# A change to a kernel

A Trainium2 kernel in raw Bass. Each change is traced through the code before it is run; then its result is given, and at the end why.

## The inputs

The reference program's inputs, by name, type and shape:

~~~text
x: float32 [12500, 64]
src: int32 [412500]
dst: int32 [412500]
edge_weight1: float32 [412500, 1]
L0_gnn_W1: float32 [64, 64]
L0_gnn_b1: float32 [64]
L0_gnn_W2: float32 [64, 64]
L0_gnn_b2: float32 [64]
L1_gnn_eW1: float32 [129, 128]
L1_gnn_eb1: float32 [128]
L1_gnn_eW2: float32 [128, 128]
L1_gnn_eb2: float32 [128]
L1_gnn_nW1: float32 [192, 128]
L1_gnn_nb1: float32 [128]
L1_gnn_nW2: float32 [128, 64]
L1_gnn_nb2: float32 [64]
~~~

## The kernel

This version passes the check below. Parts that the changes do not touch are left out, as marked.

~~~python
import concourse.bass as bass
from concourse import mybir
from contextlib import ExitStack
import math
N_NODES = 12500
N_EDGES = 412500
P = 128
NB = 100
ROWS = NB * P
TI = 3224
LAST = N_EDGES - 127 * TI
PAD = 98 * P
EP = TI * P
ND = 99
NBK = 98
F = 64
HID = 128
NCH = 49
# ... lines 19 to 28 left out
BLK = 98
# ... lines 30 to 34 left out
SLB = 84
SLD = 72
XC = P - SLB
XP = 64
AT_D = NCH * SLB
AT_X = AT_D + 2 * SLD
SLOTS = 4608
# ... lines 42 to 48 stand in the diff
def gnn_kernel(nc, x, src, dst, ew, W1, b1, W2, b2, eW1, eb1, eW2, eb2, nW1, nb1, nW2, nb2, out):
# ... lines 50 to 55 stand in the diff
    ACT = mybir.ActivationFunctionType
    AX = mybir.AxisListType.X
    DS = bass.ds
    root = ExitStack()
    with root:
        def sem(name):
            return root.enter_context(nc.semaphore(name))
        s_mark = sem("s_mark")
        def wait_here(e, s, v):
            e.wait_ge(s, v)
            e.sem_inc(s_mark, 1)
        def hinted(e, a, b):
            return nc.Fori(a, b, engines=bass.OrderedEngineSet([e.engine]), hint_back_edge=True)
        def past(e, s, v):
            if not isinstance(v, int) or v > 0:
                e.wait_ge(s, v)
        def sbt(ctx, name, shape, dt):
            return ctx.enter_context(nc.sbuf_tensor(name, shape, dt))
        def pst(ctx, name, dt=fp32, n=None):
            return ctx.enter_context(nc.psum_tensor(name, [P, n or (512 if dt == fp32 else 1024)], dt))
# ... lines 76 to 79 left out
        rec = dram("rec", (NBK, RECS, 2), fp32)
# ... lines 81 to 94 left out
        T3bf = ACC[:, 0:BLK * W3 // 2].bitcast(bf16)
        T3b = T3bf.rearrange("p (b f) -> p b f", f=W3)
        idn = sbt(root, "idn", [P, P], fp32)
        iota = sbt(root, "iota", [P, P], fp32)
        iof1 = sbt(root, "iof1", [P, P], fp32)
        idb = sbt(root, "idb", [P, P], bf16)
        iot1 = sbt(root, "iot1", [P, 256], bf16)
        cinv = {"d": sbt(root, "cinv_d", [P, NB], fp32), "s": sbt(root, "cinv_s", [P, NB], fp32)}
        eps = sbt(root, "eps", [P, 1], fp32)
        offi = sbt(root, "offi", [P, NCH + 1], i32)
# ... lines 105 to 117 stand in the diff
        selfc = sbt(root, "selfc", [P, 2 * NCH], fp32)
        s_w = sem("s_w")
        sm = {n: sbt(root, f"ln_{n}", [P, NB], fp32) for n in ("m", "v")}
        class Norm:
            def __init__(self, name):
                self.steps, self.root, self.n = sem(f"n_{name}"), sem(f"r_{name}"), 0
            def vector(self, e, X, sq, to=None):
# ... lines 125 to 134 left out
                e.wait_ge(self.root, 1)
# ... lines 136 to 138 left out
            def scalar(self, e):
                e.wait_ge(self.steps, 5)
                e.activation(sm["m"][:, :], sm["v"][:, :], ACT.Sqrt, bias=eps[:, 0:1], scale=1.0 / F).then_inc(self.root, 1)
# ... lines 142 to 173 left out
        class Linear:
            def __init__(self, name):
                self.turned, self.copied, self.made, self.out = (sem(f"{name}_{k}") for k in ("t", "tc", "m", "o"))
# ... lines 177 to 229 left out
        s_ld, s_fill, s_c, s_pc = sem("s_ld"), sem("s_fill"), sem("s_c"), sem("s_pc")
        s_k, s_km = sem("s_k"), sem("s_km")
        st = ExitStack()
        with st:
# ... lines 234 to 242 left out
            part = sbt(st, "part", [P, NCH + 1], fp32)
# ... lines 244 to 248 left out
            with nc.Block() as block:
# ... lines 250 to 267 left out
                def _(e):
# ... lines 269 to 292 left out
                    e.tensor_scalar(ta, E["d"][:, 0:TI], 8, None, ALU.arith_shift_right).then_inc(s_k, 1)
                    e.wait_ge(s_k, 1)
                    e.scalar_tensor_tensor(kk, ta, 128.0, kk, ALU.mult, ALU.add).then_inc(s_c, 1)
# ... lines 296 to 311 left out
                def _(e):
                    e.iota(iota[:, :], pattern=[[1, P]], base=0, channel_multiplier=0,
                           allow_small_or_imprecise_dtypes=True).then_inc(s_fill, 1)
# ... lines 315 to 319 left out
                    e.affine_select(out=idn[:, :], in_=idn[:, :], compare_op=ALU.not_equal, fill=1.0, base=0,
                                    pattern=[[-1, P]], channel_multiplier=1).then_inc(s_fill, 1)
# ... lines 322 to 355 left out
        with tz:
# ... lines 357 to 359 left out
            with lx:
                X = sbt(lx, "X0", [P, NB, F], fp32)
                l_x, l_s = sem("l_x"), sem("l_s")
# ... lines 363 to 385 left out
            with p1:
# ... lines 387 to 392 left out
                vi = sbt(p1, "vi", [P, P], i32)
                sli = sbt(p1, "sli", [P, P], i32)
                dli = sbt(p1, "dli", [P, P], i32)
# ... lines 396 to 402 stand in the diff
                w3 = sbt(p1, "w3", [P, 3, P], bf16)
                OU = [sbt(p1, f"OU{n}", [P, 2, 3 * P], bf16) for n in range(5)]
                ld = sbt(p1, "ld", [P, 3, TC], fp32)
# ... lines 406 to 429 left out
                c_init, v_key, v_oh, v_rk, v_lh, v_sb, v_ld = (sem(f"c_{n}") for n in ("init", "key", "oh", "rk", "lh", "sb", "ld"))
                v_un, v_dg, v_ep, v_mx, v_gs, p_r, p_s, p_u, p_h = (sem(f"c_{n}") for n in ("un", "dg", "ep", "mx", "gs", "pr", "ps", "pu", "ph"))
                a_c, a_u, a_h, d_ld = (sem(f"c_{n}") for n in ("ac", "au", "ah", "dld"))
                a_of, a_w, v_f, p_tr, d_bk = (sem(f"c_{n}") for n in ("aof", "aw", "vf", "ptr", "dbk"))
# ... lines 434 to 438 left out
                d_st = [sem(f"c_dst{n}") for n in range(NSLOT)]
# ... lines 440 to 447 left out
                with nc.Block() as block:
                    @block.gpsimd
                    def _(e):
# ... lines 451 to 457 left out
                        e.affine_select(out=Ui[:, :], in_=Ui[:, :], compare_op=ALU.is_ge, fill=0.0, base=0,
                                        pattern=[[1, P]], channel_multiplier=-1)
                        e.affine_select(out=last[:, :], in_=last[:, :], compare_op=ALU.not_equal, fill=1.0, base=-(P - 1),
                                        pattern=[[0, P]], channel_multiplier=1).then_inc(c_init, 1)
                        def onehots(i, g):
                            if isinstance(i, int):
                                e.wait_ge(v_key, i * 2 + 3)
                                past(e, p_s, i * NGR + (g + 1 - NGR))
                            else:
                                wait_here(e, v_key, i * 2 + 3)
# ... lines 468 to 479 left out
                    def _(e):
                        reg = e.alloc_register("chunk_at")
                        def load(c):
                            e.load([reg], offi[0:1, DS(c, 1)])
                            o = e.snap(reg, min_val=0, max_val=EP - CAP)
                            e.dma_start(ld[:, :, :], pay[:, DS(o, CAP)].rearrange("c (p t) -> p c t", t=TC)).then_inc(d_ld, 16)
                        def turn(i, rank, unit):
                            if rank:
                                e.wait_ge(v_ld, i + 1)
                                load(i + 1)
                            if unit:
                                c = i - 1
                                rows(c)
                                for n in range(NPC):
                                    b = RB[n % NSLOT]
                                    e.wait_ge(a_u, c * NU + (1 + PIECE * (n + 1)))
                                    e.dma_start(adj[n][DS(c, 1), :, :].rearrange("a p w -> p (a w)"),
                                                b[:, 0, :, :].rearrange("p u w -> p (u w)").bitcast(bf16)).then_inc(d_st[n % NSLOT], 16)
                                    for h in range(2):
                                        e.dma_start(adjT[h][n * PIECE:(n + 1) * PIECE, :, DS(c, 1), :].rearrange("u p a w -> p u (a w)"),
                                                    b[halves[h], 1, :, :].bitcast(bf16)).then_inc(d_st[n % NSLOT], 16)
                        def rows(c):
                            e.wait_ge(a_w, c * NAW + 4)
                            e.dma_start(bk[:, :, DS(c * SLB, SLB)], sdr[0:BLK, :, 0:SLB]).then_inc(d_bk, 16)
# ... lines 504 to 517 stand in the diff
                        with hinted(e, 2, NCH) as i:
                            turn(i, True, True)
                        turn(NCH, False, True)
                        for n in range(NSLOT):
# ... lines 522 to 528 stand in the diff
                            v = i * NGR + g
                            b = R[g % 2]
                            e.wait_ge(v_oh, v + 1)
                            past(e, v_rk, v - 1)
                            past(e, a_c, v if g else v - 1)
# ... lines 534 to 597 left out
                        def step(i, u, before):
                            counts(i, u)
                            if u == 0 and before:
                                sums(i - 2, 47)
                                sums(i - 2, 48)
                            if u == 1 and before:
                                sums(i - 2, 49)
                                selves(i - 2)
                            if u >= 4:
                                sums(i - 1, u - 3)
                        def turn(i, rank, unit, tail, before):
                            for g in range(NGR):
                                k, us = units(i, g, unit, tail)
                                if rank:
                                    if g + 1 < NGR:
                                        ranks(i, g + 1)
                                    else:
                                        ranks(i + 1, 0)
                                for u in us[:2]:
                                    step(k, u, before)
                                if unit and g == 0:
                                    buckets(i - 1, NGR - 1)
                                if unit and g == 1:
                                    turned(i - 1)
                                if rank and g >= 2:
                                    buckets(i, g - 1)
                                for u in us[2:]:
                                    step(k, u, before)
                                if rank and g == 1:
                                    buckets(i, 0)
# ... lines 628 to 641 left out
                    def _(e):
# ... lines 643 to 650 left out
                        def record(c):
# ... lines 652 to 655 left out
                            e.activation(rct[0:BLK, :, :].rearrange("p j v -> p v j"),
                                         S[0:BLK, 0:2 * P].rearrange("p (v n) -> p v n", n=P)[:, :, SLB:P], ACT.Copy).then_inc(a_w, 1)
# ... lines 658 to 685 left out
                        def turn(i, rank, unit, tail, before):
                            for g in range(NGR):
                                k, us = units(i, g, unit, tail)
                                if rank:
                                    if g + 1 < NGR:
                                        count(i, g + 1)
                                    else:
                                        count(i + 1, 0)
                                    widen(i, g)
                                if unit and g == 1:
                                    targets(i - 1)
                                for n, u in enumerate(us):
                                    if unit and g == 0 and n == 2:
                                        record(i - 1)
                                    keep(k, u)
                                    if u == 1 and before:
                                        result(k - 2)
                                if unit and g == 0 and not us:
                                    record(i - 1)
# ... lines 705 to 710 left out
                            turn(j * 2 + 2, True, True, True, True)
                        turn(NCH, False, True, True, True)
                        turn(NCH + 1, False, False, True, True)
# ... lines 714 to 720 stand in the diff
                        e.sem_inc(v_key, 1)
                        e.memset(mg[:, :], 0.0).then_inc(v_gs, 1)
                        e.memset(E3[:, :, 3 * F:W3], 1.0)
                        def keys(i):
                            e.wait_ge(d_ld, i * 16 + 16)
                            e.wait_ge(v_key, i * 2 + 2)
                            past(e, v_oh, i * NGR)
                            e.tensor_scalar(kd[:, :], ld[:, 0, :], ddc[:, 0:1], None, ALU.subtract).then_inc(v_key, 1)
                            e.wait_ge(v_key, i * 2 + 3)
                            e.tensor_scalar(ddc[:, :], ddc[:, :], 128.0, None, ALU.add).then_inc(v_key, 1)
# ... lines 731 to 759 left out
                        def filled(i):
# ... lines 761 to 767 left out
                            e.tensor_scalar(sli[0:K, :], vi[0:K, :], 8, None, ALU.arith_shift_right).then_inc(v_f, 1)
# ... lines 769 to 777 left out
                        def parts(i):
                            e.wait_ge(a_w, i * NAW + 2)
                            e.tensor_tensor(wr[0:KEYS, :], wf[0:KEYS, :], w3[0:KEYS, 0, :], ALU.subtract).then_inc(v_f, 1)
# ... lines 781 to 783 left out
                            e.tensor_tensor(w3[0:KEYS, 2, :], wr[0:KEYS, :], w3[0:KEYS, 1, :], ALU.subtract).then_inc(v_f, 1)
# ... lines 785 to 800 left out
                        def diagonal(i):
# ... lines 802 to 807 left out
                            e.tensor_copy(TD[:, :], T3af[:, DS(c * (2 * W3), 2 * W3)]).then_inc(v_dg, 1)
# ... lines 809 to 842 left out
                        def step(i, u, before):
                            unit(i, u)
                            if u == 30:
                                counted(i - 1, 0)
                            if u == 5 and before:
                                counted(i - 2, 1)
                            if before and 6 <= u < 6 + EPI:
                                finish(i - 2, u - 6)
                            if u == 25:
                                diagonal(i)
                        def turn(i, rank, unit_, tail, before):
                            for g in range(NGR):
                                k, us = units(i, g, unit_, tail)
                                if rank and g == NGR - 4:
                                    keys(i + 1)
                                for u in us[:2]:
                                    step(k, u, before)
                                if rank:
                                    ranks(i, g)
                                early = 4 if g == 1 else 3
                                for u in us[2:early]:
                                    step(k, u, before)
                                if unit_ and g == 1:
                                    sorted_(i - 1)
                                if rank:
                                    if g == 0:
                                        payload(i)
                                    places(i, g)
                                if unit_ and g == 0:
                                    filled(i - 1)
                                if unit_ and g == 2:
                                    parts(i - 1)
                                for u in us[early:]:
                                    step(k, u, before)
# ... lines 877 to 892 left out
                        e.tensor_reduce(eq[:, 0:1], mx[:, 0:BLK], AX, ALU.max).then_inc(v_key, 1)
                        e.tensor_reduce(eq[:, 1:2], mg[:, 1:NU], AX, ALU.max).then_inc(v_key, 1)
                        e.tensor_reduce(mxd[:, :], mx[:, BLK:KEYS], AX, ALU.max).then_inc(v_key, 1)
                        e.wait_ge(v_key, nm + 3)
                        e.tensor_scalar(eq[:, 0:1], eq[:, 0:1], P + 0.5, None, ALU.is_ge).then_inc(v_key, 1)
                        e.tensor_scalar(eq[:, 1:2], eq[:, 1:2], MOST, None, ALU.is_ge).then_inc(v_key, 1)
                        e.tensor_scalar(mxd[:, :], mxd[:, :], SLD + 0.5, None, ALU.is_ge).then_inc(v_key, 1)
                        e.wait_ge(v_key, nm + 6)
                        e.tensor_tensor(flag[:, :], flag[:, :], eq[:, 0:1], ALU.add).then_inc(v_key, 1)
                        e.wait_ge(v_key, nm + 7)
                        e.tensor_tensor(flag[:, :], flag[:, :], eq[:, 1:2], ALU.add).then_inc(v_key, 1)
                        e.wait_ge(v_key, nm + 8)
                        e.tensor_tensor(flag[:, :], flag[:, :], mxd[:, :], ALU.add).then_inc(v_key, 1)
                        e.tensor_tensor(mxr[:, :], mxr[:, :], lim[:, :], ALU.is_gt).then_inc(v_key, 1)
                        e.wait_ge(v_key, nm + 10)
                        e.tensor_reduce(mxd[:, :], mxr[:, :], AX, ALU.max).then_inc(v_key, 1)
                        e.wait_ge(v_key, nm + 11)
                        e.tensor_tensor(flag[:, :], flag[:, :], mxd[:, :], ALU.add).then_inc(v_key, 1)
            fv = ExitStack()
            with fv:
                pv = pst(fv, "pv")
                with nc.Block() as block:
                    @block.tensor
                    def _(e):
                        e.wait_ge(v_key, nm + 12)
                        e.matmul(pv[:, 0:1], lhsT=onef[:, :], rhs=flag[:, :], start=True, stop=True).then_inc(c_init, 1)
                    @block.vector
                    def _(e):
                        e.wait_ge(c_init, 4)
                        e.tensor_scalar(flagi[:, :], pv[:, 0:1], 0.5, None, ALU.is_ge)
                        e.tensor_scalar(flagj[:, 0:1], pv[:, 0:1], 0.5, None, ALU.is_ge)
                        e.tensor_scalar(flagj[:, 1:2], pv[:, 0:1], 0.5, None, ALU.is_lt)
            hx = ExitStack()
            with hx:
                RG = sbt(hx, "RG", [P, NPC, PW], fp8)
                H2 = sbt(hx, "H2", [P, NB, F], fp32)
                zero = sbt(hx, "zeroh", [P, 2 * W3], bf16)
                DG = [sbt(hx, f"DGh{n}", [P, 2, P], bf16) for n in range(2)]
                TD = [sbt(hx, f"TDh{n}", [P, 2 * W3], bf16) for n in range(2)]
                scc = [sbt(hx, f"scch{n}", [P, 2], fp32) for n in range(2)]
                raw = sbt(hx, "rawh", [P, 2, W3], fp32)
# ... lines 934 to 943 stand in the diff
                    return [(halves[h], adj[n][DS(i, 1), halves[h], :].rearrange("a p w -> p (a w)")) for h in range(2)]
                def backward(i, n):
# ... lines 946 to 989 stand in the diff
                    h_v = sem(f"h_v{name}")
                    r = int(name)
                    b_g, b_p, b_l = r * NCH, r * NCH * NPC, r * NCH * 32
                    cx = ExitStack()
                    with cx:
                        ps = [pst(cx, f"hp{name}{n}") for n in range(2)]
                        with nc.Block() as block:
                            @block.sync
                            def _(e):
                                def turn(i):
                                    for n in range(NPC):
                                        past(e, h_p, i * NPC + (b_p + n + 1 - NPC))
# ... lines 1002 to 1017 stand in the diff
                                    e.wait_ge(h_e, i + (b_g + 1))
                                    e.matmul(ps[b][:, 0:2 * W], lhsT=ones[:, :], rhs=zero[:, 0:2 * W], start=True, stop=True)
                                    for n in range(NPC):
                                        wait_here(e, h_l[n], i * 32 + (b_l + 32))
                                        for k_ in range(2 * PIECE):
                                            for h in range(2):
                                                ins = e.matmul(ps[b][:, h * W:(h + 1) * W], lhsT=RG[:, n, k_ * 256 + h * P:k_ * 256 + (h + 1) * P],
                                                               rhs=tin3[:, n * 2 * PIECE + k_, 0:W], start=False, stop=True, skip_group_check=True)
                                        ins.then_inc(h_p, 1)
                                    e.wait_ge(h_d, i + (b_g + 1))
                                    for h in range(2):
                                        ins = e.matmul(ps[b][:, h * W:(h + 1) * W], lhsT=DG[b][:, h, :], rhs=TD[b][:, h * W3:h * W3 + W],
                                                       start=False, stop=True, skip_group_check=True)
                                    ins.then_inc(h_g, 1)
# ... lines 1032 to 1037 left out
                            def _(e):
# ... lines 1039 to 1059 left out
                                def finish(i, b):
# ... lines 1061 to 1066 left out
                                    if count:
                                        did(e.tensor_scalar(eq[:, :], raw[:, :, 3 * F], 1.0, None, ALU.max), i)
                                        did(e.reciprocal(eq[:, :], eq[:, :]), i)
                                        did(e.tensor_copy(cinv[k][:, DS(c * 2, 2)], eq[:, :]), i)
                                    else:
                                        did(e.tensor_copy(eq[:, :], cinv[k][:, DS(c * 2, 2)]), i)
                                    q = eq[:, :].unsqueeze(2).to_broadcast([P, 2, F])
                                    if parts is None:
                                        did(e.tensor_tensor(H2[:, DS(c * 2, 2), :], et[:, :, :], q, ALU.mult), i)
                                    else:
                                        did(e.tensor_tensor(et[:, :, :], et[:, :, :], q, ALU.mult), i)
                                        split3(lambda ins: did(ins, i), e, E3, et[:, :, :], et[:, :, :])
# ... lines 1079 to 1100 stand in the diff
                    @block.vector
                    def _(e):
                        nf = [6]
                        def link(ins):
# ... lines 1105 to 1107 left out
                        v = acc64[:, 0:BLK, :]
                        link(e.tensor_scalar(v, v, 0.0, None, ALU.max))
                        split3(link, e, T3a, v, H2[:, 0:BLK, :])
# ... lines 1111 to 1113 left out
        X = sbt(root, "X", [P, NB, F], fp32)
        WB = sbt(root, "WB", [P, HID], bf16)
        wb3 = sbt(root, "wb3", [P, 3, HID], bf16)
        wbr = sbt(root, "wbr", [P, 2, HID], fp32)
        s_wb = sem("s_wb")
        vx = ExitStack()
        with vx:
            xci = sbt(vx, "xci", [P, NX], i32)
            xsi = sbt(vx, "xsi", [P, NX], i32)
            xti = sbt(vx, "xti", [P, NX], i32)
# ... lines 1124 to 1129 stand in the diff
            with nc.Block() as block:
                @block.sync
                def _(e):
                    e.wait_ge(l_s, 13)
                    load_x(e, X, l_x)
# ... lines 1135 to 1149 stand in the diff
                    e.memset(WB[:, :], 0.0)
                    e.memset(X[:, :, :], 0.0).then_inc(l_s, 1)
                    nw = 13
# ... lines 1153 to 1158 left out
                    link(e.tensor_tensor(wbr[:, 0, :], nW["w1b"][:, :], wb3[:, 0, :], ALU.subtract))
                    link(e.tensor_copy(wb3[:, 1, :], wbr[:, 0, :]))
                    link(e.tensor_tensor(wbr[:, 1, :], wbr[:, 0, :], wb3[:, 1, :], ALU.subtract))
# ... lines 1162 to 1165 left out
                    nx = 0
                    def step(ins):
                        nonlocal nx
# ... lines 1169 to 1186 stand in the diff
                    step(e.tensor_scalar(flagj[:, 1:2], xov[:, 1:2], 0.5, None, ALU.is_lt))
        def taken(e):
            return e.value_load(flagi[0:1, 0:1], min_val=0, max_val=1)
        gx = ExitStack()
        with gx:
            g_bar, g_ld, g_st, g_v = sem("g_bar"), sem("g_ld"), sem("g_st"), sem("g_v")
            q_i, q_b, q_t, q_e, q_m, q_a = v_oh, v_rk, v_lh, v_un, p_r, p_s
            q_g, q_o, q_w = ([sem(f"g_{n}{m}") for m in range(8)] for n in "gow")
            gE = {k: sbt(gx, f"gE_{k}", [P, TI], i32) for k in "sd"}
# ... lines 1196 to 1219 left out
            with nc.Block() as block:
# ... lines 1221 to 1277 left out
                def _(e):
                    with e.If(taken(e)):
# ... lines 1280 to 1284 left out
                        for n in range(4):
                            if n == 0:
                                e.dma_start(gs[:, :], src[0:16].rearrange("(a n) -> a n", a=1)).then_inc(q_w[7], 16)
                            with e.Fori(0, G8) as j:
                                for m in range(8):
                                    wait_here(e, q_i, j * 24 + (3 * m + 3))
                                    e.indirect_dma_start(gG[:, 0:F], None, gt_h, bass.IndirectOffsetOnAxis(ap=gi[:, 0:1], axis=0)).then_inc(q_g[m], 16)
                                    e.indirect_dma_start(gA[:, :], None, gt_acc, bass.IndirectOffsetOnAxis(ap=go[:, 0:1], axis=0)).then_inc(q_o[m], 16)
                                    wait_here(e, q_a, j * 8 + (m + 1))
                                    e.indirect_dma_start(gt_acc, bass.IndirectOffsetOnAxis(ap=go[:, 0:1], axis=0), gA[:, :], None).then_inc(q_w[m], 16)
# ... lines 1295 to 1330 left out
                def _(e):
                    with e.If(taken(e)):
# ... lines 1333 to 1349 left out
                        for n, (fr, to) in enumerate(HOPS):
                            with e.Fori(0, G8) as j:
                                for m in range(8):
                                    e.wait_ge(q_w[m - 1], j * 16 + (n * G8 * 16 + 16))
                                    e.tensor_copy(gi[:, :], gE[fr][:, DS(j * 8 + m, 1)]).then_inc(q_i, 1)
                                    e.tensor_copy(go[:, :], gE[to][:, DS(j * 8 + m, 1)]).then_inc(q_i, 1)
                                    e.tensor_copy(gf[:, :], gE[to][:, DS(j * 8 + m, 1)]).then_inc(q_i, 1)
# ... lines 1357 to 1386 left out
        u_0, u_r, u_1, u_2, u_q = (sem(f"u_{n}") for n in ("0", "r", "1", "2", "q"))
        u_d = [sem(f"u_d{n}") for n in range(3)]
        u_t, u_c, u_m, u_b = lin.turned, lin.copied, lin.made, calls[0] * NG
        tx = ExitStack()
        with tx:
# ... lines 1392 to 1404 left out
            with nc.Block() as block:
                @block.sync
                def _(e):
                    with nc.allow_non_contiguous_dma(reason="34104 row numbers, once"):
                        e.dma_start(tidx[0:XT, :, :].rearrange("n b t -> n (b t)"), tix.rearrange("b t n -> n (b t)")).then_inc(o_s, 16)
# ... lines 1410 to 1414 left out
                                    Pst[g % 3][:, :, :, :].rearrange("p j c h -> p j (c h)")).then_inc(u_d[g % 3], 16)
                        e.dma_start(tab_q3.rearrange("(b p) f -> p b f", p=P)[:, g * GB:(g + 1) * GB, :],
                                    rows_q(g).rearrange("p j c h -> p j (c h)")).then_inc(u_q, 16)
# ... lines 1418 to 1424 stand in the diff
                    for g in range(NG + 1):
                        if g < NG:
                            if g >= 2:
# ... lines 1428 to 1462 left out
                def _(e):
                    norm2.vector(e, X, acc64, H1n[:, :, :])
                    for g in range(NG + 1):
                        if g < NG:
# ... lines 1467 to 1470 left out
                            e.tensor_tensor(rQ[g % 2][:, :, :], sums(pQ2, g), rows_q(g)[:, :, 0, :], ALU.subtract).then_inc(u_r, 1)
                        if g >= 1:
# ... lines 1473 to 1475 left out
                            e.tensor_tensor(rows_q(q)[:, :, 2, :], rQ[q % 2][:, :, :], rows_q(q)[:, :, 1, :], ALU.subtract).then_inc(u_2, 1)
        l_rec = [sem(f"l_rec{h}") for h in range(4)]
        l_pl = [sem(f"l_pl{n}") for n in range(2)]
        l_oh, l_ob, l_w, l_t, l_tc, l_p, l_y, l_2, l_zb, l_z, l_a, l_add = (
            sem(f"l_{n}") for n in ("oh", "ob", "w", "t", "tc", "p", "y", "2", "zb", "z", "a", "add"))
        def skewed(e, slots, ngl, turns):
            depth = max(n for slot in slots for n, _ in slot)
            def turn(i, first, last):
                for g in range(depth if last else ngl):
                    for slot in slots:
                        steps = [f(i, g - n) for n, f in slot if (g >= n or not first) and (g < n or not last)]
                        while steps:
                            steps = [x for x in steps if next(x, None)]
# ... lines 1489 to 1499 left out
        with cx:
# ... lines 1501 to 1525 left out
            l_o, l_sk, l_tr, l_r = sem("l_o"), sem("l_sk"), sem("l_tr"), sem("l_r")
            l_k = sem("l_k")
            l_sd, l_gq = ([sem(f"l_{n}{q}") for q in range(2)] for n in ("sd", "gq"))
# ... lines 1529 to 1537 left out
            def part(c, g):
# ... lines 1539 to 1547 left out
            with nc.Block() as block:
                @block.sync
                def _(e):
                    def store(i, q):
                        e.wait_ge(l_add, i * 2 + (q + 3))
                        e.dma_start(gt_agg[DS(i * (2 * P) + q * P, P), :], ao[q][:, :]).then_inc(l_o, 16)
                    def turn(i, begun):
                        for j in range(6):
                            q, n = divmod(j, 3)
                            k = i * 2 + q
                            if n == 0:
                                done(e, l_p, i, (q - 1) * GB9 - 1)
                                e.dma_start(Pb[q][:, :, :], tab_p[DS(i * (2 * P) + q * P, P), :].rearrange("p (c h) -> p c h", c=3)).then_inc(l_pl[q], 16)
                                e.dma_start(Qb[q][:, :, :], tab_q3[DS(i * (2 * P) + q * P, P), :].rearrange("p (c h) -> p c h", c=3)).then_inc(l_pl[q], 16)
                                e.dma_start(skt[q][0:NTL, :], bk[DS(k, 1), 0, :].rearrange("a (t n) -> (a t) n", n=P)).then_inc(l_sd[q], 16)
                            done(e, l_p, i, (q - 1) * GB9 + (n + 1) * GPP - 1)
                            b, t0, t1 = n, n * PWD, (n + 1) * PWD
                            s = l_rec[n]
                            if n < 2:
                                e.dma_start(sdb[b][:, :, :], bk[DS(k, 1), :, t0:t1].to_broadcast([P, 2, PWD])).then_inc(s, 16)
                            else:
                                e.dma_start(sdb[b][:, 0, :], bk[DS(k, 1), 0, t0:t1].to_broadcast([P, PWD])).then_inc(s, 16)
                                e.dma_start(sdb[b][:, 1, 0:AT_D - t0], bk[DS(k, 1), 1, t0:AT_D].to_broadcast([P, AT_D - t0])).then_inc(s, 16)
                            for r in range(3):
                                e.dma_start(WR[b][3 * r:3 * r + 3, :], wk[DS(k, 1), :, t0:t1].rearrange("a c n -> (a c) n")).then_inc(s, 16)
                            if j == 1 and begun:
                                store(i - 1, 1)
                            if j == 4:
                                store(i, 0)
# ... lines 1577 to 1641 left out
                def _(e):
                    with e.If(fits(e)):
                        e.wait_ge(l_k, 1)
                        for b in range(NBK):
                            if b >= 2:
                                e.wait_ge(l_p, (b - 1) * GB9 + OFF)
                            for t in range(NXT):
                                e.indirect_dma_start(Qx[b % 2][0:XT, t, :], None, tab_q3,
                                                     bass.IndirectOffsetOnAxis(ap=tidx[0:XT, b, t:t + 1], axis=0)).then_inc(l_gq[b % 2], 16)
# ... lines 1651 to 1653 left out
                def _(e):
                    with e.If(fits(e)):
# ... lines 1656 to 1662 left out
                        def silu_2(i, g):
# ... lines 1664 to 1667 left out
                            e.activation(part(0, g), Zb[g % 2][:, :].rearrange("p (j n) -> p j n", n=HID), ACT.Silu).then_inc(l_z, 1)
# ... lines 1669 to 1671 left out
                def _(e):
                    with e.If(fits(e)):
# ... lines 1674 to 1718 left out
                        def rest(i, g):
                            done(e, l_z, i, g)
                            e.tensor_tensor(part(1, g), Z[g % 2][:, :].rearrange("p (j n) -> p j n", n=HID), part(0, g),
                                            ALU.subtract).then_inc(l_r, 1)
# ... lines 1723 to 1734 left out
        with cx:
            x_bar, x_ld, x_st = sem("x_bar"), sem("x_ld"), sem("x_st")
# ... lines 1737 to 1765 left out
            with nc.Block() as block:
# ... lines 1767 to 1782 left out
                def _(e):
                    with e.If(spills(e)):
# ... lines 1785 to 1788 left out
                        with e.Fori(0, TI // M8) as j:
                            for m in range(M8):
                                wait_here(e, x_i, j * (3 * M8) + (3 * m + 3))
                                e.indirect_dma_start(xP[:, :], None, tab_p, bass.IndirectOffsetOnAxis(ap=xi[0][:, 0:1], axis=0)).then_inc(x_q[m], 16)
                                e.indirect_dma_start(xQ3[:, :], None, tab_q3, bass.IndirectOffsetOnAxis(ap=xi[1][:, 0:1], axis=0)).then_inc(x_q[m], 16)
# ... lines 1794 to 1964 left out
~~~

## The check

Each version is built for the chip and then run in the instruction-level simulator with its race detector on. The run must end, and the outputs must be finite and agree with the reference within bounds. A version can fail by a data race, a semaphore race, a deadlock, NaN or inf, wrong values, a read of memory that it has not written, or a refusal by the build. The simulator fills memory that was never written with NaN and refuses most reads of bytes that still belong to an earlier tile.

## Change 1, to the kernel above

~~~diff
--- before.py
+++ after.py
@@ -42,7 +42,9 @@
 NX = SLOTS - AT_X
 NXT = 3
 XT = NX // NXT
-RECS = NCH * XC + 1
+RECS = NCH * XC
+RND = NX // 8 + 1
+LEAD = 5
 RISE = 1.24
 WIDE = [min(P, 8 * math.ceil((RISE * (t + 1) + 5.5 * math.sqrt(RISE * (t + 1)) + 3) / 8)) for t in range(TC)]
 NTL = SLOTS // P
@@ -50,6 +52,7 @@
     fp32 = mybir.dt.float32
     bf16 = mybir.dt.bfloat16
     i32 = mybir.dt.int32
+    u16 = mybir.dt.uint16
     fp8 = mybir.dt.float8e4
     f32r = mybir.dt.float32r
     ALU = mybir.AluOpType
@@ -105,13 +108,12 @@
         flag = sbt(root, "flag", [P, 1], fp32)
         flagi = sbt(root, "flagi", [P, 1], i32)
         flagj = sbt(root, "flagj", [P, 2], i32)
-        idr = sbt(root, "idr", [P, 8 * NCH], fp32)
-        offs = sbt(root, "offs", [P, NX], i32)
+        found = [sbt(root, f"found{n}", [P, 8 * NCH], fp32) for n in range(3)]
         och = sbt(root, "och", [P, NX], i32)
-        over = sbt(root, "over", [P, NX, 2], fp32)
-        kbase = sbt(root, "kbase", [P, 1], fp32)
         tidx = sbt(root, "tidx", [P, NBK, NXT], i32)
-        o_r, o_i, o_v, o_f, o_g, o_s = (sem(f"o_{n}") for n in ("r", "i", "v", "f", "g", "s"))
+        o_r, o_i, o_v, o_k, o_s = (sem(f"o_{n}") for n in ("r", "i", "v", "k", "s"))
+        def half(t, n, h):
+            return t.bitcast(u16).rearrange("p (n h) -> p n h", h=2)[:, 0:n, h]
         pio = sbt(root, "pio", [P, 2], fp32)
         ones = sbt(root, "ones", [P, P], bf16)
         onef = sbt(root, "onef", [P, P], fp32)
@@ -396,7 +398,6 @@
                 sdf = sbt(p1, "sdf", [P, 2, P], fp32)
                 sdr = sbt(p1, "sdr", [P, 2, P], bf16)
                 rct = sbt(p1, "rct", [P, XC, 2], fp32)
-                zrec = sbt(p1, "zrec", [P, 2], fp32)
                 mxd = sbt(p1, "mxd", [P, 1], fp32)
                 wf = sbt(p1, "wf", [P, P], fp32)
                 wr = sbt(p1, "wr", [P, P], fp32)
@@ -504,14 +505,12 @@
                             for q in range(2):
                                 e.dma_start(bk[DS(c * 2 + q, 1), :, AT_D:AT_X].rearrange("a x (r n) -> (a r) x n", n=SLD),
                                             sdr[BLK + 2 * q:BLK + 2 * q + 2, :, 0:SLD]).then_inc(d_bk, 16)
-                            e.dma_start(rec[:, DS(c * XC + 1, XC), :], rct[0:BLK, :, :]).then_inc(d_bk, 16)
+                            e.dma_start(rec[:, DS(c * XC, XC), :], rct[0:BLK, :, :]).then_inc(d_bk, 16)
                             e.wait_ge(v_f, c * NVF + 8)
                             e.dma_start(wk[:, :, DS(c * SLB, SLB)], w3[0:BLK, :, 0:SLB]).then_inc(d_bk, 16)
                             for q in range(2):
                                 e.dma_start(wk[DS(c * 2 + q, 1), :, AT_D:AT_X].rearrange("a x (r n) -> (a r) x n", n=SLD),
                                             w3[BLK + 2 * q:BLK + 2 * q + 2, :, 0:SLD]).then_inc(d_bk, 16)
-                        e.wait_ge(v_key, 2)
-                        e.dma_start(rec[:, 0:1, :].rearrange("b a v -> b (a v)"), zrec[0:BLK, :]).then_inc(o_s, 16)
                         load(0)
                         turn(0, True, False)
                         turn(1, True, True)
@@ -522,7 +521,6 @@
                             e.wait_ge(d_st[n], 48 * NCH * (2 if n < 3 else 1))
                         e.wait_ge(d_ld, 16 * (NCH + 1))
                         e.wait_ge(d_bk, NBD * NCH)
-                        e.wait_ge(o_s, 16)
                     @block.tensor
                     def _(e):
                         def ranks(i, g):
@@ -714,7 +712,6 @@
                         result(NCH - 1)
                     @block.vector
                     def _(e):
-                        e.memset(zrec[:, :], 0.0)
                         e.memset(ddc[:, :], 0.0).then_inc(v_key, 1)
                         e.memset(mxr[:, :], 0.0)
                         e.memset(mx[:, :], 0.0).then_inc(v_mx, 1)
@@ -934,10 +931,9 @@
                 et = sbt(hx, "eth", [P, 2, F], fp32)
                 eq = sbt(hx, "eqh", [P, 2], fp32)
                 E3 = sbt(hx, "E3h", [P, 2, W3], bf16)
-                recs = sbt(hx, "recs", [P, NCH * XC, 2], fp32)
-                ids = sbt(hx, "ids", [P, NCH * XC], fp32)
+                recs = sbt(hx, "recs", [P, RECS, 2], fp32)
+                keyed = [sbt(hx, f"keyed{n}", [P, RECS], fp32) for n in range(3)]
                 m8 = sbt(hx, "m8", [P, 8], fp32)
-                oid = sbt(hx, "oid", [P, NX], fp32)
                 h_l = [sem(f"h_l{n}") for n in range(NPC)]
                 h_p, h_g, h_d, h_e = (sem(f"h_{n}") for n in "pgde")
                 def forward(i, n):
@@ -946,44 +942,36 @@
                     return [(halves[h], adjT[h][DS(i, 1), :, n * PIECE:(n + 1) * PIECE, :].rearrange("a p d w -> p (a d w)")) for h in range(2)]
                 def load_recs(e):
                     e.wait_ge(o_i, 1)
-                    e.dma_start(recs[0:BLK, :, :], rec[:, 1:RECS, :]).then_inc(o_r, 16)
+                    e.dma_start(recs[0:BLK, :, :], rec[:, :, :]).then_inc(o_r, 16)
                 def clear_recs(e):
-                    e.memset(over[:, :, :], 0.0)
                     e.memset(recs[:, :, :], 0.0).then_inc(o_i, 1)
                 def number_recs(e):
-                    e.iota(ids[:, :].rearrange("p (c j) -> p c j", j=XC), pattern=[[XP, NCH], [1, XC]], base=1, channel_multiplier=0,
-                           allow_small_or_imprecise_dtypes=True)
-                    e.iota(kbase[:, :], pattern=[[0, 1]], base=0, channel_multiplier=RECS,
-                           allow_small_or_imprecise_dtypes=True).then_inc(o_i, 1)
-                def find_over(e):
-                    e.wait_ge(o_i, 2)
-                    e.wait_ge(o_r, 16)
-                    e.scalar_tensor_tensor(ids[:, :], recs[:, :, 0], 0.5, ids[:, :], ALU.is_ge, ALU.mult).then_inc(o_v, 1)
-                def next_over(e, i):
-                    wait_here(e, o_v, i * 3 - 2)
-                    e.max(out=m8[:, :], in_=ids[:, :]).then_inc(o_v, 1)
-                    wait_here(e, o_v, i * 3 - 1)
-                    e.tensor_copy(idr[:, DS(i * 8 - 8, 8)], m8[:, :]).then_inc(o_v, 1)
-                    e.match_replace(out=ids[:, :], in_to_replace=m8[:, :], in_values=ids[:, :], imm_value=0.0).then_inc(o_v, 1)
-                def over_found(e):
-                    e.wait_ge(o_v, 3 * NCH - 2)
-                    e.tensor_scalar(och[:, :], idr[:, 0:NX], -1.0, None, ALU.add).then_inc(o_v, 1)
-                    e.wait_ge(o_v, 3 * NCH - 1)
-                    e.tensor_scalar(och[:, :], och[:, :], 6, None, ALU.arith_shift_right).then_inc(o_v, 1)
-                    e.wait_ge(o_v, 3 * NCH)
-                    e.tensor_scalar(och[:, :], och[:, :], 0.0, None, ALU.max).then_inc(o_v, 1)
-                    e.wait_ge(o_v, 3 * NCH + 1)
-                    e.scalar_tensor_tensor(oid[:, :], och[:, :], float(XC - XP), idr[:, 0:NX], ALU.mult, ALU.add).then_inc(o_v, 1)
-                    e.wait_ge(o_v, 3 * NCH + 2)
-                    e.tensor_scalar(offs[:, 0:NX], oid[:, :], kbase[:, 0:1], None, ALU.add).then_inc(o_f, 1)
-                def fetch_over(e):
-                    e.wait_ge(o_f, 1)
-                    for n in range(NX):
-                        if n and n % 8 == 0:
-                            e.wait_ge(o_g, 16 * n)
-                        e.indirect_dma_start(over[0:BLK, n, :], None, rec.rearrange("b n v -> (b n) v"),
-                                             bass.IndirectOffsetOnAxis(ap=offs[0:BLK, n:n + 1], axis=0)).then_inc(o_g, 16)
-                    e.wait_ge(o_g, 16 * NX)
+                    for n in range(3):
+                        e.iota(half(keyed[n][:, :], RECS, 1).rearrange("p (c j) -> p c j", j=XC), pattern=[[8 * XP, NCH], [8, XC]],
+                               base=128, channel_multiplier=0).then_inc(o_i, 1)
+                def key_recs(e, k):
+                    n = k // 2
+                    if k == 0:
+                        e.wait_ge(o_i, 4)
+                        e.wait_ge(o_r, 16)
+                    if k % 2 == 0:
+                        part = recs[:, :, 0] if n == 0 else half(recs[:, :, :].rearrange("p n v -> p (n v)"), 2 * RECS, 2 - n).rearrange("p (n v) -> p n v", v=2)[:, :, 1]
+                        e.tensor_copy(half(keyed[n][:, :], RECS, 0), part).then_inc(o_k, 1)
+                    else:
+                        e.wait_ge(o_k, k)
+                        e.scalar_tensor_tensor(keyed[n][:, :], recs[:, :, 0], 0.5, keyed[n][:, :], ALU.is_ge, ALU.mult).then_inc(o_k, 1)
+                def next_over(e, n, k):
+                    b = (0, 3 * (NCH - LEAD), 3 * (2 * NCH - 1 - LEAD))[n]
+                    if isinstance(k, int):
+                        past(e, o_v, k * 3 + b)
+                        e.max(out=m8[:, :], in_=keyed[n][:, :]).then_inc(o_v, 1)
+                        e.wait_ge(o_v, k * 3 + (b + 1))
+                    else:
+                        wait_here(e, o_v, k * 3 + b)
+                        e.max(out=m8[:, :], in_=keyed[n][:, :]).then_inc(o_v, 1)
+                        wait_here(e, o_v, k * 3 + (b + 1))
+                    e.tensor_copy(found[n][:, DS(k * 8, 8)], m8[:, :]).then_inc(o_v, 1)
+                    e.match_replace(out=keyed[n][:, :], in_to_replace=m8[:, :], in_values=keyed[n][:, :], imm_value=0.0).then_inc(o_v, 1)
                 def dense(name, mat, tin, k, count, parts):
                     W = W3 if count else 3 * F
                     tin3 = tin.rearrange("p (b f) -> p b f", f=W3)
@@ -1002,16 +990,14 @@
                                         for part, v in mat(i, n):
                                             e.dma_start(RG[part, n, :].bitcast(bf16), v).then_inc(h_l[n], 16)
                                 turn(0)
+                                if r == 0:
+                                    load_recs(e)
                                 with e.Fori(1, NCH) as i:
                                     turn(i)
-                                if r == 0:
-                                    load_recs(e)
                             @block.gpsimd
                             def _(e):
                                 if r == 0:
                                     number_recs(e)
-                                if r == 2:
-                                    fetch_over(e)
                             @block.tensor
                             def _(e):
                                 def turn(i, b):
@@ -1079,22 +1065,26 @@
                                         did(e.tensor_copy(parts[:, DS(c * (2 * W3), 2 * W3)], E3[:, :, :].rearrange("p h w -> p (h w)")), i)
                                 seen = NV - 4
                                 diagonal(0, 0)
-                                if r == 1:
-                                    find_over(e)
                                 def turn(i, b):
                                     nonlocal seen
                                     seen = 0
                                     diagonal(i, b)
                                     finish(i, 1 - b)
-                                    if r == 1:
-                                        next_over(e, i)
-                                with e.Fori(0, NCH // 2) as j:
+                                    if r == 0 and isinstance(i, int) and 2 <= i < 8:
+                                        key_recs(e, i - 2)
+                                    if r == 0 and (not isinstance(i, int) or i >= LEAD):
+                                        next_over(e, 0, i - LEAD)
+                                    if r:
+                                        next_over(e, r, i - 1)
+                                early = 4 if r == 0 else 0
+                                for j in range(early):
+                                    turn(j * 2 + 1, 1)
+                                    turn(j * 2 + 2, 0)
+                                with e.Fori(early, NCH // 2) as j:
                                     turn(j * 2 + 1, 1)
                                     turn(j * 2 + 2, 0)
                                 seen = 0
                                 finish(NCH, 0)
-                                if r == 1:
-                                    over_found(e)
                 dense("0", backward, T3bf, "s", True, None)
                 linear("a", H2, nW["W1s"], add_bias("b1s"))
                 with nc.Block() as block:
@@ -1124,6 +1114,7 @@
             xsb = sbt(vx, "xsb", [P, NX], bf16)
             xw3 = sbt(vx, "xw3", [P, 3, NX], bf16)
             xwr = sbt(vx, "xwr", [P, NX], fp32)
+            xwf = sbt(vx, "xwf", [P, NX], fp32)
             xov = sbt(vx, "xov", [P, 2], fp32)
             pov = pst(vx, "pov")
             x_v = sem("x_v")
@@ -1135,15 +1126,15 @@
                     e.wait_ge(l_s, 18)
                     for n in range(3):
                         e.dma_start(WB[3 * n:3 * n + 3, :], wb3[0:3, n, :]).then_inc(s_wb, 16)
-                    e.wait_ge(x_v, 9)
+                    e.wait_ge(x_v, 13)
                     e.dma_start(tix.rearrange("b t n -> b (t n)"), xti[0:BLK, :]).then_inc(o_s, 16)
                     e.dma_start(bk[:, 0, AT_X:SLOTS], xsb[0:BLK, :]).then_inc(o_s, 16)
                     e.dma_start(wk[:, :, AT_X:SLOTS], xw3[0:BLK, :, :]).then_inc(o_s, 16)
                     e.wait_ge(s_wb, 48)
-                    e.wait_ge(o_s, 64)
+                    e.wait_ge(o_s, 48)
                 @block.tensor
                 def _(e):
-                    e.wait_ge(x_v, 10)
+                    e.wait_ge(x_v, 14)
                     e.matmul(pov[:, 0:1], lhsT=onef[:, :], rhs=xov[:, 0:1], start=True, stop=True).then_inc(x_v, 1)
                 @block.vector
                 def _(e):
@@ -1169,18 +1160,23 @@
                         nx += 1
                         ins.then_inc(x_v, 1)
                         e.wait_ge(x_v, nx)
-                    step(e.tensor_copy(xci[:, :], over[:, :, 0]))
+                    e.wait_ge(o_v, 3 * (3 * NCH - 2 - LEAD))
+                    step(e.tensor_copy(xci[:, :], half(found[0][:, :], NX, 0)))
                     step(e.tensor_scalar(xsi[:, :], xci[:, :], 8, None, ALU.arith_shift_right))
                     step(e.tensor_copy(xsb[:, :], xsi[:, :]))
                     step(e.tensor_scalar(xci[:, :], xci[:, :], 255, None, ALU.bitwise_and))
+                    step(e.tensor_copy(och[:, :], half(found[0][:, :], NX, 1)))
+                    step(e.tensor_scalar(och[:, :], och[:, :], 9, None, ALU.arith_shift_right))
                     step(e.scalar_tensor_tensor(xti[:, :], och[:, :], 256.0, xci[:, :], ALU.mult, ALU.add))
-                    step(e.tensor_copy(xw3[:, 0, :], over[:, :, 1]))
-                    step(e.tensor_tensor(xwr[:, :], over[:, :, 1], xw3[:, 0, :], ALU.subtract))
+                    step(e.tensor_copy(half(xwf[:, :], NX, 1), half(found[1][:, :], NX, 0)))
+                    step(e.tensor_copy(half(xwf[:, :], NX, 0), half(found[2][:, :], NX, 0)))
+                    step(e.tensor_copy(xw3[:, 0, :], xwf[:, :]))
+                    step(e.tensor_tensor(xwr[:, :], xwf[:, :], xw3[:, 0, :], ALU.subtract))
                     step(e.tensor_copy(xw3[:, 1, :], xwr[:, :]))
                     step(e.tensor_tensor(xw3[:, 2, :], xwr[:, :], xw3[:, 1, :], ALU.subtract))
-                    step(e.tensor_scalar(xov[:, 0:1], idr[:, NX:NX + 1], 0.5, None, ALU.is_ge))
-                    e.wait_ge(x_v, 11)
-                    nx = 11
+                    step(e.tensor_scalar(xov[:, 0:1], found[0][:, NX:NX + 1], 0.0, None, ALU.is_gt))
+                    e.wait_ge(x_v, 15)
+                    nx = 15
                     step(e.tensor_copy(xov[:, 1:2], flagi[:, :]))
                     step(e.tensor_tensor(xov[:, 1:2], xov[:, 1:2], pov[:, 0:1], ALU.add))
                     step(e.tensor_scalar(flagj[:, 0:1], xov[:, 1:2], 0.5, None, ALU.is_ge))
@@ -1418,7 +1414,7 @@
                     for n in range(3):
                         e.wait_ge(u_d[n], 16 * ((NG - n + 2) // 3))
                     e.wait_ge(u_q, 16 * NG + 16)
-                    e.wait_ge(o_s, 80)
+                    e.wait_ge(o_s, 64)
                 @block.tensor
                 def _(e):
                     e.wait_ge(norm2.steps, 8)
~~~

### Trace

1. The hunks in order.
- Constants: `RECS` falls to 49·44 = 2156; `RND` and `LEAD = 5` are new.
- Root tiles: `u16` is added. `idr`, `offs`, `over`, `kbase` go and `found[0..2]` [P,392] fp32 arrive. `o_f`, `o_g` go and `o_k` arrives; `half` is a u16 view.
- p1: `zrec`, its DMA, its memset and the `o_s` wait go. Record c is stored at `c * XC`.
- hx: `ids`, `oid` go and `keyed[0..2]` arrive. `load_recs`, `clear_recs`, `number_recs` change; `key_recs` and `next_over` are new.
- dense: `load_recs` moves from after the Fori to after `turn(0)`; `fetch_over` goes; the searches run in r = 0, 1, 2 with `early` unrolled trips.
- vx: `xwf` is added, the `x_v` counts change, and results are decoded from `found`.
- `o_s` targets fall by 16.

2. Sizes. `AT_D` = 49·84 = 4116, `AT_X` = 4260, `NX` = 348. `found` holds 392 words, so `half(found, NX, h)` and column 348 lie inside. The r = 0 rounds are i = 5..48, k = 0..43, giving 352 columns and covering 0..348. For r = 1 and 2, k = 0..47 gives 384 columns. All columns read are written.

3. Key encoding. The high half is 128 + 512c + 8j, at most 128 + 24576 + 344 = 25048. As an fp32 word that is positive, with exponent field from 1 to 195, so it is a finite normal number, and word order is key order. Multiplying by 1.0 or 0.0 keeps or clears it exactly. Keys differ per record, so the three searches return the same order. Decode: 128 + 8j ≤ 472 < 512, so `>> 9` gives c. Exhausted slots give zero in all three, which decodes to row 0 with weight 0.

4. Halves of the weight. For n = 1, `half(..., 2 * RECS, 1)` with `[:, :, 1]` reads the weight's upper 16 bits; n = 2 reads the lower. The copies are u16 to u16, below 2^24 and so exact. `xwf` rebuilds half 1 from `found[1]` and half 0 from `found[2]`, which matches. The id copy is fp32 to u16; the decode `>> 8` and `& 255` is consistent with a value that fits, though the line forming it is left out.

5. `o_v` counts. r = 0 has 44 rounds, ending at 132 = 3·(49−5). r = 1 starts at 132 and ends at 276 = 3·(97−5), the r = 2 base. r = 2 ends at 420, and the decode waits for 3·(147−2−5) = 420. Each round waits before max for the previous copy and replace, and before copy/replace for `b + 3k + 1`. This closes.

6. `o_k` counts. k = 0..5 run at i = 2..7. At i = 5, `key_recs(3)` waits o_k ≥ 3 before `next_over(0, 0)` reads `keyed[0]`, so its multiply (the second increment) is complete. `keyed[1]` is covered by the wait for 5 at k = 5. `keyed[2]` is finished in r = 0 and first searched in r = 2, two blocks later on the same engine. The loop `Fori(4, 24)` continues at i = 9, after the unrolled 1..8.

7. `x_v` and `o_s`. Steps before the matmul: four, then three for `och` and `xti`, two for `xwf`, four for `xw3`/`xwr`, and one for `xov`, which is 14. The sync wait 13 covers all that it stores; the matmul waits 14 and makes 15. `o_s`: three stores make 48 and the later `tidx` load makes 64. Both agree.

8. The removed p1 lines. The `zrec` wait `v_key, 2` guarded only that DMA, and the `o_s` wait of 16 went with its increment. Row 0 is no longer read as a zero record. Closed.

9. The moved `load_recs`. The question is what orders `recs` being cleared before it is loaded. The load is:
`e.wait_ge(o_i, 1)`
`e.dma_start(recs[0:BLK, :, :], rec[:, :, :])`
The increments of `o_i` are one from `e.memset(recs[:, :, :], 0.0).then_inc(o_i, 1)` and three from the iotas in `number_recs`. `key_recs` waits for 4, so all four are expected on this one semaphore.

10. Who runs these. `number_recs` is on GpSimd in dense "0", with no wait before its first iota. The printed GpSimd block is complete and does not contain `clear_recs`. The call to `clear_recs` is in an omitted part; its definition precedes dense, and no complete printed block contains it. The likely home is the omitted head of the dense vector function, and in any case an engine stream other than the printed GpSimd one.

11. Does something else order the load after the clear? In `turn(0)` on sync, with r = 0, `past(e, h_p, i * NPC + (b_p + n + 1 - NPC))` has values 1 − NPC up to 0. `past` skips a wait for v ≤ 0, so sync waits on nothing in turn 0. In the old place, after `Fori(1, NCH)`, the `h_p` waits followed matmuls, which themselves waited on `h_e` and, through later tiles, on `h_d`. Thus by then vector's early work had already been ordered before the load. That ordering is lost.

12. By hand: sync issues the turn 0 DMAs and stands at o_i ≥ 1. GpSimd's first iota completes and sets o_i = 1. The wait passes although the `recs` memset may still be running or not started. Equally the memset may bring the first increment. Different increments can meet the wait, and which one does is a matter of timing. The overview page of the Trainium skill says that engines run in parallel and synchronize only through semaphores, so nothing else holds the load back.

13. Consequence: the DMA into `recs[0:BLK]` can overlap the memset of the same bytes, and zeros can replace loaded records. The ambiguous wait comes before that overlapping write.

14. Remaining places. The strided u16 outputs of iota and copy are in SBUF at 2-byte aligned addresses, which the SBUF page allows; the iota lacks the flag that its fp32 neighbours carry, and the Trainium skill does not say whether u16 needs it. hx grows by 25872 − 10016 = 15856 bytes per partition, while root shrinks by 1044; the total cannot be formed.

15. Ranking: the `o_i` wait is the fault met first, at the start of dense "0". The `recs` data race follows from it. A build refusal over the iota or space is only possible. The forecast is a semaphore race, resting on the placement of the omitted `clear_recs` call inferred in step 10.

Verdict before the run: it fails with a semaphore race (chance of passing: 14 in 100).

### Result

The version failed with a semaphore race.

~~~text
SemaphoreRace: SP (I-10449) waits for semaphore $102 o_i >= 1, which can be met by Pool (I-10522) (incremented it to 1) and also by Pool (I-10522) (incremented it to 1), Pool (I-10523) (incremented it to 2), Pool (I-10524) (incremented it to 4): on hardware the wait may pass after either.
~~~

## Trying a fix

Step 12 found this. SP's I-10449 is the wait in `load_recs`, `o_i >= 1`; Pool's I-10522 to I-10524 are the three iotas. The last reaches 4, so the fourth increment is the `recs` memset's. Only a wait for all four is sure to include it.

~~~diff
--- before.py
+++ after.py
@@ -942,5 +942,5 @@
                     return [(halves[h], adjT[h][DS(i, 1), :, n * PIECE:(n + 1) * PIECE, :].rearrange("a p d w -> p (a d w)")) for h in range(2)]
                 def load_recs(e):
-                    e.wait_ge(o_i, 1)
+                    e.wait_ge(o_i, 4)
                     e.dma_start(recs[0:BLK, :, :], rec[:, :, :]).then_inc(o_r, 16)
                 def clear_recs(e):
~~~

Four is the full count of `o_i`, so no subset of increments can meet the wait, and the memset precedes the load. The iotas wait for nothing, and `key_recs` already needs the same 4 before it can run, so a deadlock is unlikely; the left-out call of `clear_recs` likely stands before the turns. The build got through. Left as risks are the key arithmetic and the counts of the searches, which the first fault may have hidden. Chance of passing: 82 in 100.

The patched version passed the check.

The run confirms the repair in the simulator; the patched version was not run on a chip. Waiting for all four cures the fault but over-orders: the load, and SP's later turns behind it, now also wait for the iotas, which the load does not need. "The last reaches 4, so the fourth increment is the `recs` memset's" is loosely put: the increment to 4 was the last iota's, and by subtraction the memset made the one to 3. "Only a wait for all four" is too strong, as a semaphore of the memset's own would also serve. Where `clear_recs` runs stays a guess.

## Why change 1 failed

The rule is in the message: a wait must not be satisfiable by different increments. An uncounted increment is safe when it is ordered after the wait or after the increments that the wait counted; here neither held between the memset and the iotas.

Before the change `load_recs` stood after the `Fori(1, NCH)` trips, whose `h_p` waits likely put the memset before the load. A chip could be harmed too (not run): the overview page says engines synchronize only through semaphores, so a late memset can wipe loaded records.

The trace in hindsight. The forecast was right. Steps 9 to 12 decided it, and they hold in what they say of the printed lines. Two details elsewhere are false. Step 1 calls `next_over` new, but the version before the change already defines `next_over(e, i)`, and the change rewrites it. Step 6 puts the first search of `keyed[2]` two blocks later; it is two `dense` calls later, with at least the printed vector block in between as well. The forecast rests on neither. The sums hold on recount: 132, 276 and 420 for `o_v`, 14 for `x_v`, 25048 for the largest key, 15856 bytes for hx.

Step 10 inferred from left-out lines where `clear_recs` runs. The message fits, since the Pool instructions it lists skip the value 3, but it does not name the memset. Step 11's earlier protection also rests on left-out lines. The second fault, the overwrite of `recs`, is gone in the patched version, because the load's wait now counts the memset as well. Step 14's doubts about the iota flag and space are settled for the build by that pass.

To carry over. When a wait is moved earlier, list every increment of its semaphore and check which earlier waits had been ordering the one that matters. A wait for 1 on a semaphore raised by two engines does not say which of them finished, unless the increments it does not count are ordered after the wait or after the one it counts.
